# A change to a kernel

A Trainium2 kernel in raw Bass. Each change is traced through the code before it is run; then its result is given, and at the end why.

## The kernel

This version passes the check below. Parts that the changes do not touch are left out, as marked.

~~~python
import concourse.bass as bass
from concourse import mybir
from contextlib import ExitStack
def gnn_resnorm_kernel(nc, x, dst_ext, src_idx, ea10_t, ea3, ew, w1cat, fc1_w2, fc2_w2, lam,
                       cheb_wt, cheb_b, wsrc_t, bsrc, wdst_t, bdst, attn, gat_bias, out):
    fp32, i32, u8 = mybir.dt.float32, mybir.dt.int32, mybir.dt.uint8
    ALU = mybir.AluOpType
    ACT = mybir.ActivationFunctionType
    AX = mybir.AxisListType.X
    N, F = x.shape
    P = 128
    K = src_idx.shape[1]
    EP = P * K
    KF = K * F
    NONE = 200000
    EPS = 1e-5
    BIG = 1e30
    NP, NR = 125, N // 125
    ND = 10
    SPANS = ((0, 4), (4, 6), (6, 8), (8, 10))
    RC = NR // ND
    GC = 7
    KG = K // GC
    T1 = 7
    N1 = K // T1
    LC = 14
    LW = KF // LC
    H = w1cat.shape[1]
    HIN = w1cat.shape[0]
    W1C, W2C = fc1_w2.shape[1], fc2_w2.shape[1]
    WC = W1C + W2C
    S3 = 3.0 ** 0.5
    L0_ROUNDS = 10
    KC = 64
    FEW_MAX = KC
    XS_FIRST = 56
    XS_FILL = -(-(K - XS_FIRST) // (L0_ROUNDS - 1))
    EC = P * KC
    KCF = KC * F
    PACK = 32768
    L1_LINKS = 13
    node_tab = nc.dram_tensor("node_tab", [N, 2], fp32).ap()
    deg_tab = nc.dram_tensor("deg_tab", [N, 1], fp32).ap()
    out_tab = nc.dram_tensor("out_tab", [N + P, F], fp32).ap()
    few_tab = nc.dram_tensor("few_tab", [EC, F], fp32).ap()
    few_pos = nc.dram_tensor("few_pos", [EP, 1], fp32).ap()
    ids_tab = nc.dram_tensor("ids_tab", [P, 4 * K], fp32).ap()
    agg_tab = nc.dram_tensor("agg_tab", [EP, F], fp32).ap()
    x3_tab = nc.dram_tensor("x3_tab", [P, KF], fp32).ap()
    ctx = ExitStack()
    with ctx:
        def sb(name, shape, dt=fp32):
            return ctx.enter_context(nc.sbuf_tensor(name, shape, dt))
        def sem(name):
            return ctx.enter_context(nc.semaphore(name))
        gates = sb("gates", [P, K, 8])
        XS, XD, G, A, B, C = (sb(n, [P, KF]) for n in ("XS", "XD", "G", "A", "B", "C"))
        mask_f = sb("mask_f", [P, KF + 4], u8)
        U = sb("U", [P, 3 * T1 * P])
        r3 = sb("r3", [P, K * 3])
        last = sb("last", [P, K])
        m_first = sb("m_first", [P, K])
        m_last = sb("m_last", [P, K])
# ... lines 64 to 66 left out
        n3s, n3d, n2s, n2d = (norms[:, i, :] for i in range(4))
# ... lines 68 to 70 left out
        ptr = sb("ptr", [P, K], i32)
        s1, s2, s3 = (sb(n, [P, K]) for n in ("s1", "s2", "s3"))
        ident = sb("ident", [P, P])
        M = sb("M", [P, P])
        MT = sb("MT", [P, P])
        cr = sb("cr", [P, F])
        flag = sb("flag", [1, 1], i32)
        tick = sb("tick", [P, 16])
        c_bias = sb("c_bias", [P, F])
        c_attn = sb("c_attn", [P, F])
# ... lines 81 to 89 left out
        seg_last = U[:, 2360:2360 + K]
        spare = U[:, 2210:2211]
        bcm = U[:, 2220:2220 + P]
        RN = NR
# ... lines 94 to 108 left out
        MF = gt[:, 0:P]
# ... lines 110 to 117 left out
        BD = [U[:, P * i:P * (i + 1)] for i in range(5)]
        Wa, Wb, Wc = (U[:, P * i:P * (i + 1)] for i in range(5, 8))
        w1_sb = sb("w1_sb", [HIN, 2 * H])
        in48 = sb("in48", [P, 2 * T1, 48])
        vt = sb("vt", [P, 2 * T1, 3, 8])
        w2_sb = G[0:H, KF - WC:KF]
        psW = ctx.enter_context(nc.psum_tensor("psW", [P, 2, 1024], fp32))
        psH = ctx.enter_context(nc.psum_tensor("psH", [P, 1024], fp32))
        psC = ctx.enter_context(nc.psum_tensor("psC", [P, 512], fp32))
        def bank(i):
            return psW[:, i // 2, 512 * (i % 2):512 * (i % 2) + 512]
        def row(t):
            return t[:, 0:KF].rearrange("p (k f) -> p k f", f=F)
        def row_t(t):
            return t[:, 0:KF].rearrange("p (k f) -> p f k", f=F)
        def fm(t):
            return t[:, 0:KF].rearrange("p (f k) -> p f k", k=K)
        def over_f(s):
            return s.unsqueeze(2).broadcast_to([P, s.shape[1], F])
        def over_f_fm(s):
            return s.unsqueeze(1).broadcast_to([P, F, s.shape[1]])
        s_idx = sem("s_idx")
# ... lines 140 to 185 left out
        scan_done = sem("scan_done")
        carry_done = sem("carry_done")
        table_ready = sem("table_ready")
        table_stored = sem("table_stored")
        got = [sem(f"got{i}") for i in range(GC)]
        ticked = sem("ticked")
        few_zeroed = sem("few_zeroed")
        mode_ready = sem("mode_ready")
# ... lines 194 to 243 left out
        agg_v = agg_tab.rearrange("(p k) f -> p (k f)", p=P)
        sum_v = out_tab[0:N, :].rearrange("(p c r) f -> p c (r f)", p=NP, c=ND)
        node_v = deg_tab.rearrange("(p c r) w -> p c (r w)", p=NP, c=ND)
        DX = [B[0:NP, u * RC * F:(u + 1) * RC * F] for u in range(2)]
        DN = [B[0:NP, 2 * RC * F + u * RC:2 * RC * F + (u + 1) * RC] for u in range(2)]
        DS = A[0:NP, 0:RC * F]
        DQ = A[0:NP, RC * F:2 * RC * F]
        block = ctx.enter_context(nc.Block())
        @block.sync
        def _(sp):
# ... lines 254 to 277 left out
            def store_table(r):
                sp.wait_ge(table_ready, r + 1)
                sp.dma_start(agg_v, A[:]).then_inc(table_stored, 16)
# ... lines 281 to 312 left out
            def load_dense(t):
                u = t % 2
                sp.dma_start(DX[u], x_v[:, t, :]).then_inc(x_in[u], 16)
                sp.dma_start(DN[u], node_v[:, t, :]).then_inc(x_in[u], 16)
            def dense_span(w):
                sp.wait_ge(dense_go, w + 1)
                t0, t1 = SPANS[w]
                for t in range(t0, min(t0 + 2, t1)):
                    load_dense(t)
                for t in range(t0, t1):
                    if t > t0:
                        sp.wait_ge(sums_used, t)
                    sp.dma_start(DS, sum_v[:, t, :]).then_inc(sums_in, 16)
                    if t > t0:
                        sp.wait_ge(dense_ready, t)
                        sp.dma_start(out_v[:, t - 1, :], DX[(t - 1) % 2]).then_inc(dense_stored[(t - 1) % 2], 16)
                        if t + 1 < t1:
                            sp.wait_ge(dense_stored[(t - 1) % 2], 16 * ((t - 1) // 2 + 1))
                            load_dense(t + 1)
                sp.wait_ge(dense_ready, t1)
                sp.dma_start(out_v[:, t1 - 1, :], DX[(t1 - 1) % 2]).then_inc(dense_stored[(t1 - 1) % 2], 16)
            sp.wait_ge(added, 16 * K)
            dense_span(0)
            sp.wait_ge(x3_ready, 1)
            sp.dma_start(x3_tab, XD[:]).then_inc(x3_spilled, 16)
            for r in range(4):
                store_table(2 + r)
                if 1 + r < len(SPANS):
                    dense_span(1 + r)
            sp.wait_ge(xd_free, 1)
            sp.dma_start(XD[:], x3_tab).then_inc(x3_back, 16)
            sp.wait_ge(res_stored, 16 * K)
            for u in range(2):
                sp.wait_ge(dense_stored[u], 16 * (ND // 2))
        @block.gpsimd
        def _(pool):
            for j, (sm, n) in enumerate(((hist_mm, 2), (hid_ready, 1), (wts_ready, 1), (ticked, 1),
                                         (w1_used[0], 1), (w1_used[1], 1), (w2_used[0], 1), (w2_used[1], 1))):
                nc.gpsimd.memset(tick[:, j:j + 1], 0.0).then_inc(sm, n)
            nc.gpsimd.memset(blank[:, :, 0], float(NONE)).then_inc(blank_ready, 1)
            nc.gpsimd.memset(blank[:, :, 1], 0.0).then_inc(blank_ready, 1)
            nc.gpsimd.memset(ident[:], 1.0).then_inc(iota_done, 1)
            nc.gpsimd.iota(iota_i, [[1, RN]], base=0, channel_multiplier=0).then_inc(c_iota, 1)
            nc.gpsimd.iota(iota_q, [[1, P]], base=0, channel_multiplier=0).then_inc(c_iota, 1)
            nc.gpsimd.iota(node_row[:, :, 0].bitcast(i32), [[1, K]], base=0, channel_multiplier=K).then_inc(c_iota, 1)
            nc.gpsimd.iota(f_place.bitcast(i32), [[1, KC]], base=1, channel_multiplier=KC).then_inc(c_iota, 1)
            nc.gpsimd.memset(MF, 1.0).then_inc(c_far, 1)
            nc.gpsimd.iota(spare.bitcast(i32), [[1, 1]], base=N, channel_multiplier=1).then_inc(c_iota, 1)
            nc.gpsimd.memset(zeros, 0.0).then_inc(zeros_ready, 1)
            nc.gpsimd.memset(ones[:], 1.0).then_inc(iota_done, 1)
            nc.gpsimd.memset(M[:], 1.0).then_inc(iota_done, 1)
            nc.gpsimd.memset(MT[:], 1.0).then_inc(iota_done, 1)
            pool.wait_ge(iota_done, 4)
            nc.gpsimd.affine_select(ident[:], ident[:], [[-1, P]], ALU.is_equal, 0.0, base=0,
# ... lines 367 to 369 left out
            pool.wait_ge(c_far, 1)
            nc.gpsimd.affine_select(MF, MF, [[1, P]], ALU.is_gt, 0.0, base=0, channel_multiplier=-1).then_inc(c_far, 1)
            nc.gpsimd.affine_select(MT[:], MT[:], [[-1, P]], ALU.is_gt, 0.0, base=0,
                                    channel_multiplier=1).then_inc(iota_done, 1)
            def gather(dst, table, idx, bound, k, w=F):
                return nc.gpsimd.indirect_dma_start(dst[:, k * w:(k + 1) * w], None, table,
                                                    bass.IndirectOffsetOnAxis(idx[:, k:k + 1], 0),
                                                    bounds_check=bound, oob_is_err=False)
            def scatter(table, src, idx, k, w=F):
                return nc.gpsimd.indirect_dma_start(table, bass.IndirectOffsetOnAxis(idx[:, k:k + 1], 0),
                                                    src[:, k * w:(k + 1) * w], None, bounds_check=N - 1,
                                                    oob_is_err=False)
# ... lines 382 to 394 left out
            def gather_round(r, ticks):
                pool.wait_ge(ticked, r + ticks)
                pool.wait_ge(table_stored, r * 16 + 16)
                nc.gpsimd.tensor_tensor(tick[:, 8:9], ident[:, 0:1], ident[:, 0:1], ALU.add).then_inc(ticked, 1)
                for k in range(K):
                    gather(G, agg_tab, ptr, EP - 1, k).then_inc(got[k // KG], 16)
# ... lines 401 to 430 left out
            with pool.Else():
                for k in range(XS_FIRST, K):
                    gather(XS, x, src_g, N - 1, k).then_inc(xs_got, 16)
                with pool.Fori(0, L0_ROUNDS - 1) as i:
                    pool.wait_ge(ticked, i + 1)
                    pool.wait_ge(g_stored, i * 16 + 16)
                    nc.gpsimd.tensor_tensor(tick[:, 8:9], ident[:, 0:1], ident[:, 0:1], ALU.add).then_inc(ticked, 1)
                    for k in range(K):
                        gather(G, agg_tab, ptr, EP - 1, k).then_inc(g_got[k // KG], 16)
            gather_round(0, L0_ROUNDS)
            pool.wait_ge(deg_stored, 16)
            pool.wait_ge(deg_idx_ready, 2)
            for n2, idx in ((n2d, s1), (n2s, s2)):
                for k in range(K):
                    gather(n2, deg_tab, idx[:].bitcast(i32), N - 1, k, 1).then_inc(deg_got, 16)
            pool.wait_ge(table_stored, 32)
            pool.wait_ge(ids_back, 16)
            pool.wait_ge(out_zeroed, 32)
            for k in range(K):
                gather(G, agg_tab, ptr, EP - 1, k).then_inc(got[k // KG], 16)
                pool.wait_ge(merged_ready, k + 1)
                if k:
                    pool.wait_ge(added, 16 * k)
                nc.gpsimd.indirect_dma_start(out_tab, bass.IndirectOffsetOnAxis(add_to[:, k:k + 1], 0),
                                             C[:, k * F:(k + 1) * F], None, bounds_check=N + P - 1,
                                             oob_is_err=True, compute_op=ALU.add).then_inc(added, 16)
            pool.wait_ge(added, 16 * K)
            for k in range(K):
                gather(C, out_tab, dst_g, N - 1, k).then_inc(out_d_got, 16)
            pool.wait_ge(dense_go, 1)
            for k in range(K):
                gather(G, out_tab, src_g, N - 1, k).then_inc(out_s_got[k // KG], 16)
            with pool.Fori(2, 6) as r:
                gather_round(r, L0_ROUNDS - 1)
            for u in range(2):
                pool.wait_ge(dense_stored[u], 16 * (ND // 2))
            for k in range(K):
                if k % KG == 0:
                    pool.wait_ge(res_ready, k // KG + 1)
                scatter(out, A, idx_last, k).then_inc(res_stored, 16)
        @block.tensor
        def _(pe):
            pe.wait_ge(iota_done, 7)
            for t in range(2):
                pe.wait_ge(bc_ready, t + 1)
                nc.tensor.matmul(psC[:, P * t:P * (t + 1)], bcm, ident[:], start=True, stop=True).then_inc(bc_done, 1)
            def carry(q, src, matrix, width=F):
                pe.wait_ge(scan_done, q + 1)
                rhs = fm(src)[:, :, K - 1] if matrix is M else fm(src)[:, :, 0]
                nc.tensor.matmul(psC[:, 0:F], matrix[:], rhs, start=True, stop=True).then_inc(carry_done, 1)
            def carry1(q, src, lhs):
                pe.wait_ge(scan_done, q + 1)
                nc.tensor.matmul(psC[:, 0:src.shape[1]], lhs, src, start=True, stop=True).then_inc(carry_done, 1)
            carry1(0, s1[:, K - 1:K], M[:])
            carry1(1, s1[:, 0:1], MT[:])
# ... lines 486 to 490 left out
            with pe.Fori(0, K // 2) as i:
                for u in range(2):
# ... lines 493 to 495 left out
                    nc.tensor.matmul(psW[:, 0, 512:RN], hot_p[u][:, 0:P], hot_c[u][:, 512:RN], start=False,
                                     stop=False, skip_group_check=True).then_inc(hist_mm, 1)
            for o, w in ((0, 512), (512, RN - 512)):
                mm = nc.tensor.matmul(psW[:, 0, o:o + w], zb[:, 0:P], zb[:, 0:w], start=False, stop=True,
# ... lines 500 to 505 left out
            pe.wait_ge(count_ready, 1)
            nc.tensor.matmul(psC[0:1, 0:P], f_one[:, 0:1], ident[:], start=True, stop=True).then_inc(count_done, 1)
            pe.wait_ge(mode_ready, 1)
            few = pe.value_load(flag[0:1, 0:1], min_val=0, max_val=1)
# ... lines 510 to 548 left out
            with pe.Fori(0, K) as k:
                pe.wait_ge(diag_ready, k + (K + 1))
                nc.tensor.matmul(psC[:, 0:P], ones[:], diag[:], start=True, stop=True).then_inc(same_done, 1)
                pe.wait_ge(equal_ready, k + 1)
                nc.tensor.matmul(psC[:, P:P + F], B[:, 0:P], A[:, bass.ds(k * F, F)], start=True, stop=True).then_inc(merged_mm, 1)
            taken = [0]
            def linear(pairs, chunks=range(LC)):
                for c in chunks:
                    g = taken[0]
                    if g >= 4:
                        pe.wait_ge(lin_out, g - 3)
                    o = psW[:, (g // 2) % 2, 512 * (g % 2):512 * (g % 2) + LW]
                    for i, (t, w) in enumerate(pairs):
                        mm = nc.tensor.matmul(o, w, t[:, c * LW:(c + 1) * LW], start=(i == 0),
                                              stop=(i == len(pairs) - 1))
                    mm.then_inc(lin_mm, 1)
                    taken[0] += 1
            for layer in range(2):
                q = 6 + 2 * layer
                carry(q, B, M)
                pe.wait_ge(lin_in, 3 * layer + 1)
                linear([(C, Wa), (A, Wb)])
                carry(q + 1, C, M)
                pe.wait_ge(lin_in, 3 * layer + 2)
                linear([(C, Wa), (XS, Wb)])
                pe.wait_ge(lin_in, 3 * layer + 3)
                linear([(C, Wc), (XD, ident[:])])
                if layer == 1:
# ... lines 577 to 579 left out
                for g in range(GC):
                    pe.wait_ge(lin_part, layer * GC + g + 1)
                    cc = range(LC // GC * g, LC // GC * (g + 1))
                    linear([(C, Wc), (XS, ident[:])], cc)
# ... lines 584 to 592 left out
        def _(act):
            nstd = [0]
            def sqrt(t):
                act.wait_ge(var_ready, nstd[0] + 1)
                nc.scalar.activation(t, t, ACT.Sqrt).then_inc(std_ready, 1)
                nstd[0] += 1
            def sqrt_groups():
                for g in range(GC):
                    sqrt(s2[:, g * KG:(g + 1) * KG])
# ... lines 602 to 606 left out
            with act.Fori(0, N1 // 2) as i:
                for u in range(2):
                    n = i * 2 + u
                    W = (B, C)[u][:, 0:T1 * WC].rearrange("p (t w) -> p t w", w=WC)
# ... lines 611 to 626 left out
            def dense_roots(w):
                for t in range(*SPANS[w]):
                    sqrt(s1[0:NP, 0:2 * RC])
                    sqrt(s1[0:NP, 0:RC])
                    sqrt(s1[0:NP, 0:RC])
# ... lines 632 to 635 left out
            def take(dst, func, bias=None, chunks=range(LC)):
                for c in chunks:
                    g = taken[0]
                    act.wait_ge(lin_mm, g + 1)
                    o = psW[:, (g // 2) % 2, 512 * (g % 2):512 * (g % 2) + LW]
                    if bias is None:
                        nc.scalar.activation(dst[:, c * LW:(c + 1) * LW], o, func).then_inc(lin_out, 1)
                    else:
                        nc.scalar.activation(dst[:, c * LW:(c + 1) * LW], o, func, bias=bias).then_inc(lin_out, 1)
                    taken[0] += 1
# ... lines 646 to 664 left out
        def _(dve):
# ... lines 666 to 668 left out
            def link(ins):
                steps[0] += 1
                ins.then_inc(loop[2], 1)
                n = steps[0]
                dve.wait_ge(loop[2], n if loop[0] is None else loop[0] * loop[1] + n)
            nstd = [0]
            def root(ins):
                ins.then_inc(var_ready, 1)
                nstd[0] += 1
                dve.wait_ge(std_ready, nstd[0])
# ... lines 679 to 706 left out
            def fix(j, m):
                dve.wait_ge(carry_done, j + 1)
                link(v.tensor_copy(cr[:, 0:1], psC[:, 0:1]))
                link(v.scalar_tensor_tensor(s1[:], m[:], cr[:, 0:1], s1[:], ALU.mult, ALU.add))
# ... lines 711 to 728 left out
            def take_carry(q):
                dve.wait_ge(carry_done, q + 1)
                link(v.tensor_copy(cr[:], psC[:, 0:F]))
            def segment_sums(q, msg, acc, res):
                v.tensor_tensor_scan(acc[:], mask_f[:, 0:KF], msg[:], 0.0, ALU.mult, ALU.add).then_inc(scan_done, 1)
                dve.wait_ge(scan_done, q + 1)
                take_carry(q)
                for f in range(F):
                    o = v.scalar_tensor_tensor(row(res)[:, :, f], m_first[:], cr[:, f:f + 1], fm(acc)[:, f, :],
                                               ALU.mult, ALU.add)
                return o
            def spread(q, msg, acc):
                v.tensor_tensor_scan(acc[:, ::-1], mask_f[:, 1:KF + 1][:, ::-1], msg[:, ::-1], 0.0,
                                     ALU.mult, ALU.add).then_inc(scan_done, 1)
                dve.wait_ge(scan_done, q + 1)
                take_carry(q)
                for f in range(F):
                    o = v.scalar_tensor_tensor(fm(acc)[:, f, :], m_last[:], cr[:, f:f + 1], fm(acc)[:, f, :],
                                               ALU.mult, ALU.add)
                link(o)
            def group(g):
                return slice(g * KG, (g + 1) * KG), slice(g * KG * F, (g + 1) * KG * F)
            def layernorm(X, Q, ks=slice(0, K)):
                x, q = row(X)[:, ks, :], row(Q)[:, ks, :]
                link(v.tensor_reduce(s1[:, ks], x, AX, ALU.add))
                link(v.tensor_scalar(s1[:, ks], s1[:, ks], -1.0 / F, None, ALU.mult))
                link(v.tensor_tensor(x, x, over_f(s1[:, ks]), ALU.add))
                link(v.tensor_tensor(q, x, x, ALU.mult))
                link(v.tensor_reduce(s2[:, ks], q, AX, ALU.add))
                root(v.tensor_scalar(s2[:, ks], s2[:, ks], 1.0 / F, EPS, ALU.mult, ALU.add))
                link(v.reciprocal(s2[:, ks], s2[:, ks]))
                return v.tensor_tensor(x, x, over_f(s2[:, ks]), ALU.mult)
            def gathered(r, c=GC - 1):
                for g in range(c + 1) if c == GC - 1 else [c]:
                    dve.wait_ge(got[g], r * (16 * KG) + 16 * KG)
            link(v.tensor_tensor(s2[:], node_row[:, :, 0], last[:], ALU.mult))
            v.tensor_tensor_scan(s1[:, ::-1], mask_f[:, 1:K + 1][:, ::-1], s2[:, ::-1], 0.0,
                                 ALU.mult, ALU.add).then_inc(scan_done, 1)
            dve.wait_ge(scan_done, 2)
            fix(1, m_last)
            link(v.tensor_copy(seg_last, s1[:]))
            link(v.tensor_scalar(s3[:].bitcast(i32), srcf, 1.0 / RN, None, ALU.mult))
            link(v.tensor_copy(s2[:], s3[:].bitcast(i32)))
            link(v.scalar_tensor_tensor(s1[:], s2[:], float(-RN), srcf, ALU.mult, ALU.add))
            for test, by in ((ALU.is_lt, -1.0), (ALU.is_ge, 1.0)):
# ... lines 774 to 787 left out
            with dve.Fori(0, K) as k:
                loop[0], loop[1] = k, 1
                v.tensor_scalar(diag[:], ident[:], srcf[:, bass.ds(k, 1)], None, ALU.mult).then_inc(diag_ready, 1)
                dve.wait_ge(same_done, k + 1)
                link(v.scalar_tensor_tensor(bcm, psC[:, 0:P], srcf[:, bass.ds(k, 1)], MF, ALU.is_equal, ALU.mult,
# ... lines 793 to 823 left out
                def packed(value, out, out_col=None):
                    link(v.tensor_tensor(s1[:], kb, value, ALU.add))
                    link(v.tensor_tensor(s1[:], s1[:], live[:], ALU.mult))
                    top()
                    link(v.tensor_copy(fi, f_key))
                    if out_col is not None:
                        link(v.tensor_scalar(f_next.bitcast(i32), fi, 15, None, ALU.arith_shift_right))
                        link(v.tensor_copy(out_col, f_next.bitcast(i32)))
                    link(v.tensor_scalar(fi, fi, PACK - 1, None, ALU.bitwise_and))
                    link(v.tensor_copy(out, fi))
                def top():
                    for j in range(KC // 8):
                        link(v.max(f_key[:, 8 * j:8 * j + 8], s1[:]))
                        if j < KC // 8 - 1:
                            link(v.match_replace(s1[:], f_key[:, 8 * j:8 * j + 8], s1[:], 0.0))
                def index(out, value, where, shift=0.0):
                    link(v.scalar_tensor_tensor(ff, value, shift - NONE, where, ALU.add, ALU.mult))
                    link(v.tensor_scalar(out.bitcast(i32), ff, float(NONE), None, ALU.add))
# ... lines 842 to 900 left out
                def f_fm(t):
                    return t.rearrange("p (f k) -> p f k", k=KC)
                def f_rt(t):
                    return t.rearrange("p (k f) -> p f k", f=F)
# ... lines 905 to 943 left out
            with dve.Else():
# ... lines 945 to 952 left out
                PASS = 2 + 2 * GC
# ... lines 954 to 997 left out
            PR = G[:, 0:T1 * 96 * 8].rearrange("p (t u w) -> p t u w", u=96, w=8)
            PF = G[:, 0:T1 * 96 * 8].rearrange("p (g u w) -> p g w u", u=16, w=8)
# ... lines 1000 to 1005 left out
            with dve.Fori(0, N1 // 2) as i:
# ... lines 1007 to 1020 left out
                for u in range(2):
                    W = (B, C)[u][:, 0:T1 * WC].rearrange("p (t w) -> p t w", w=WC)
# ... lines 1023 to 1048 left out
                for u in range(2):
                    W = (B, C)[u][:, 0:T1 * WC].rearrange("p (t w) -> p t w", w=WC)
# ... lines 1051 to 1106 left out
            Q = DQ.rearrange("p (r f) -> p r f", f=F)
            S = DS.rearrange("p (r f) -> p r f", f=F)
            z1, z4 = s1[0:NP, 0:RC], s1[0:NP, RC:2 * RC]
            z2, z3 = s2[0:NP, 0:RC], s3[0:NP, 0:RC]
            def wide(z):
                return z.unsqueeze(2).broadcast_to([NP, RC, F])
            def dense_span(w):
                v.tensor_copy(cr[:, 0:1], c_bias[:, 0:1]).then_inc(dense_go, 1)
                for t in range(*SPANS[w]):
                    X = DX[t % 2].rearrange("p (r f) -> p r f", f=F)
                    deg = DN[t % 2]
                    def centre():
                        link(v.tensor_reduce(z1, X, AX, ALU.add))
                        link(v.tensor_scalar(z1, z1, -1.0 / F, None, ALU.mult))
                        link(v.tensor_tensor(X, X, wide(z1), ALU.add))
                    def squares():
                        link(v.tensor_tensor(Q, X, X, ALU.mult))
                        link(v.tensor_reduce(z2, Q, AX, ALU.add))
                    dve.wait_ge(x_in[t % 2], 32 * (t // 2 + 1))
                    centre()
                    squares()
                    link(v.tensor_scalar(z2, z2, 1.0 / F, None, ALU.mult))
                    link(v.tensor_scalar(z1, z2, 1.21, EPS, ALU.mult, ALU.add))
                    link(v.reciprocal(z1, z1))
                    link(v.tensor_scalar(z1, z1, 1.21, None, ALU.mult))
                    link(v.tensor_tensor(z2, z2, z1, ALU.mult))
                    link(v.tensor_scalar(z3, z2, EPS, None, ALU.add))
                    link(v.reciprocal(z3, z3))
                    link(v.tensor_tensor(z1, z1, z3, ALU.mult))
                    link(v.tensor_scalar(z4, deg, 1.0, None, ALU.add))
                    link(v.reciprocal(z4, z4))
                    root(v.tensor_scalar(z3, z4, 1.0, None, ALU.add))
                    link(v.tensor_tensor(z1, z1, z3, ALU.mult))
                    link(v.tensor_tensor(X, X, wide(z1), ALU.mult))
                    dve.wait_ge(sums_in, 16 * (t + 1))
                    link(v.tensor_tensor(S, S, wide(z4), ALU.mult))
                    v.tensor_tensor(X, X, S, ALU.add).then_inc(sums_used, 1)
                    dve.wait_ge(sums_used, t + 1)
                    for layer in (2, 3):
                        centre()
                        squares()
                        root(v.tensor_scalar(z1, z2, 1.0 / F, EPS, ALU.mult, ALU.add))
                        link(v.reciprocal(z1, z1))
                        o = v.tensor_tensor(X, X, wide(z1), ALU.mult)
                        if layer == 2:
                            link(o)
                            link(v.tensor_tensor(X, X, c_bias[0:NP, :].unsqueeze(1).broadcast_to([NP, RC, F]), ALU.add))
                    o.then_inc(dense_ready, 1)
                    dve.wait_ge(dense_ready, t + 1)
            def dense_out(w):
                t1 = SPANS[w][1]
                for u in range(2):
                    dve.wait_ge(dense_stored[u], 16 * ((t1 + 1 - u) // 2))
            def own_row(X, T, own, n, ks, cs):
                link(v.tensor_tensor(row(T)[:, ks, :], row(X)[:, ks, :], over_f(n[:, ks]), ALU.mult))
                link(v.tensor_tensor(T[:, cs], T[:, cs], own[:, cs], ALU.add))
                link(v.tensor_tensor(row(T)[:, ks, :], row(T)[:, ks, :], over_f(n[:, ks]), ALU.mult))
                link(v.tensor_tensor(X[:, cs], X[:, cs], T[:, cs], ALU.add))
                return layernorm(X, T, ks)
            dense_span(0)
            dense_out(0)
            dve.wait_ge(out_d_got, 16 * K)
            own_row(XD, B, C, n2d, slice(0, K), slice(0, KF)).then_inc(x3_ready, 1)
            dve.wait_ge(x3_ready, 1)
            for g in range(GC):
                ks, cs = group(g)
                dve.wait_ge(out_s_got[g], 16 * KG)
                link(own_row(XS, B, G, n2s, ks, cs))
                link(v.tensor_tensor(fm(A)[:, :, ks], row_t(XS)[:, :, ks], over_f_fm(n3s[:, ks]), ALU.mult))
            dve.wait_ge(s_wts, 16 * 20)
            link(v.tensor_tensor(Wa, BD[0], BD[2], ALU.subtract))
            link(v.scalar_tensor_tensor(Wb, BD[2], rm2, BD[1], ALU.mult, ALU.add))
            link(v.tensor_scalar(Wc, BD[2], nre2, None, ALU.mult))
            for layer in range(2):
                r = 2 + 2 * layer
                q = 6 + 2 * layer
                n = 4 * LC * layer
                m = 3 * layer
                segment_sums(q, A, B, A).then_inc(table_ready, 1)
                dve.wait_ge(table_ready, r + 1)
                link(v.scalar_tensor_tensor(row(B), row(A), nre, over_f(n3d), ALU.mult, ALU.mult))
                link(v.scalar_tensor_tensor(B[:], XD[:], rm1, B[:], ALU.mult, ALU.add))
                link(v.transpose(C[:], XD[:]))
                dve.wait_ge(table_stored, 16 * (r + 1))
                v.transpose(A[:], B[:]).then_inc(lin_in, 1)
                dve.wait_ge(lin_in, m + 1)
                dve.wait_ge(lin_out, n + LC)
                dense_span(1 + 2 * layer)
                dense_out(1 + 2 * layer)
                for g in range(GC):
                    ks, cs = group(g)
                    gathered(r, g)
                    link(v.scalar_tensor_tensor(row(B)[:, ks, :], row(G)[:, ks, :], nre, over_f(n3live[:, ks]),
                                                ALU.mult, ALU.mult))
                    link(v.scalar_tensor_tensor(B[:, cs], XS[:, cs], rm1, B[:, cs], ALU.mult, ALU.add))
                    link(v.tensor_tensor(fm(A)[:, :, ks], row_t(B)[:, :, ks], over_f_fm(n3s[:, ks]), ALU.mult))
                segment_sums(q + 1, A, C, A).then_inc(table_ready, 1)
                dve.wait_ge(table_ready, r + 2)
                link(v.transpose(C[:], XS[:]))
                v.transpose(XS[:], B[:]).then_inc(lin_in, 1)
                dve.wait_ge(lin_in, m + 2)
                link(v.tensor_tensor(row(B), row(A), over_f(n3d), ALU.mult))
                dve.wait_ge(lin_out, n + 2 * LC)
                v.transpose(C[:], B[:]).then_inc(lin_in, 1)
                dve.wait_ge(lin_in, m + 3)
                dve.wait_ge(lin_out, n + 3 * LC)
                if layer == 0:
                    link(v.transpose(XD[:], B[:]))
                    dve.wait_ge(table_stored, 16 * (r + 2))
                    dense_span(2)
                    dense_out(2)
                else:
                    dve.wait_ge(lin_out, n + 4 * LC)
                    link(v.transpose(XD[:], C[:]))
                    dve.wait_ge(table_stored, 16 * (r + 2))
                    link(v.tensor_tensor(fm(A), row_t(XD), over_f_fm(last[:]), ALU.mult))
                    spread(10, A, XD)
                for g in range(GC + 1):
                    if g < GC:
                        ks, cs = group(g)
# ... lines 1227 to 1229 left out
                    if g and layer == 0:
                        ks, cs = group(g - 1)
                        dve.wait_ge(lin_out, n + 3 * LC + LC // GC * g)
                        link(v.transpose(XS[:, cs], B[:, cs]))
                        link(v.tensor_tensor(fm(A)[:, :, ks], row_t(XS)[:, :, ks], over_f_fm(n3s[:, ks]), ALU.mult))
                    if g and layer == 1:
                        ks, cs = group(g - 1)
                        dve.wait_ge(lin_out, n + 4 * LC + 2 * (LC // GC) * g)
                        e = fm(XD)[:, :, ks]
                        link(v.transpose(XS[:, cs], A[:, cs]))
                        link(v.tensor_tensor(e, e, row_t(XS)[:, :, ks], ALU.add))
                        link(v.scalar_tensor_tensor(e, e, 0.2, e, ALU.mult, ALU.max))
                        link(v.tensor_tensor(e, e, c_attn[:].unsqueeze(2).broadcast_to([P, F, KG]), ALU.mult))
                        o = v.tensor_reduce(s3[:, ks], e.rearrange("p f k -> p k f"), AX, ALU.add)
                        if g < GC:
                            link(o)
            o.then_inc(xd_free, 1)
            dve.wait_ge(xd_free, 1)
            q = 10
            msk = mask_f[:, 0:K]
            link(v.tensor_scalar(s1[:], msk, BIG, -BIG, ALU.mult, ALU.add))
            link(v.tensor_tensor_scan(s2[:], s1[:], s3[:], -BIG, ALU.add, ALU.max))
            v.tensor_copy(A[:, 0:P], s2[:, K - 1:K].broadcast_to([P, P])).then_inc(scan_done, 1)
            link(v.tensor_scalar(A[:, P:2 * P], MT[:], BIG, -BIG, ALU.mult, ALU.add))
            dve.wait_ge(carry_done, q + 2)
# ... lines 1255 to 1257 left out
            link(v.scalar_tensor_tensor(s1[:], m_first[:], cr[:, 0:1], s1[:], ALU.mult, ALU.add))
            link(v.tensor_tensor(s2[:], s2[:], s1[:], ALU.max))
            link(v.tensor_tensor(s2[:], s2[:], last[:], ALU.mult))
            v.tensor_tensor_scan(s1[:, ::-1], mask_f[:, 1:K + 1][:, ::-1], s2[:, ::-1], 0.0,
                                 ALU.mult, ALU.add).then_inc(scan_done, 1)
            dve.wait_ge(scan_done, q + 3)
            fix(q + 2, m_last)
            v.tensor_tensor(s2[:], s3[:], s1[:], ALU.subtract).then_inc(ex_in, 1)
            dve.wait_ge(ex_out, 1)
            v.tensor_tensor_scan(s1[:], msk, s2[:], 0.0, ALU.mult, ALU.add).then_inc(scan_done, 1)
            dve.wait_ge(scan_done, q + 4)
            fix(q + 3, m_first)
            link(v.tensor_scalar(s1[:], s1[:], 1e-6, None, ALU.max))
            link(v.reciprocal(s3[:], s1[:]))
            link(v.tensor_tensor(fm(A), row_t(XS), over_f_fm(s2[:]), ALU.mult))
            link(segment_sums(q + 4, A, B, A))
            dve.wait_ge(x3_back, 16)
            for g in range(GC):
                ks, cs = group(g)
# ... lines 1277 to 1281 left out
def kernel(x, src, dst, edge_attr_10, edge_attr_3, edge_weight, L1_gnn_fc1_w1, L1_gnn_fc1_w2, L1_gnn_fc2_w1,
# ... lines 1283 to 1287 left out
    P, E = 128, src.shape[0]
    K = -(-E // P)
    pad = P * K - E
    def padded(a, value):
        a = np.asarray(a)
        return np.concatenate([a, np.full((pad,) + a.shape[1:], value, a.dtype)])
    def tiles(a, value):
        return np.ascontiguousarray(padded(a, value).reshape(P, -1))
# ... lines 1296 to 1319 left out
    aps = [nc.dram_tensor(f"in_{n}", a.shape, mybir.dt.from_np(a.dtype), kind="ExternalInput").ap()
           for n, a in arrays.items()]
    out = nc.dram_tensor("out_rows", x.shape, mybir.dt.float32, kind="ExternalOutput").ap()
# ... lines 1323 to 1326 left out
~~~

## The check

Each version is built for the chip and then run in the instruction-level simulator with its race detector on. The run must end, and the outputs must be finite and agree with the reference within bounds. A version can fail by a data race, a semaphore race, a deadlock, NaN or inf, wrong values, a read of memory that it has not written, or a refusal by the build. The simulator fills memory that was never written with NaN and refuses most reads of bytes that still belong to an earlier tile.

## Change 1, to the kernel above

~~~diff
--- before.py
+++ after.py
@@ -46,6 +46,7 @@
     few_pos = nc.dram_tensor("few_pos", [EP, 1], fp32).ap()
     ids_tab = nc.dram_tensor("ids_tab", [P, 4 * K], fp32).ap()
     agg_tab = nc.dram_tensor("agg_tab", [EP, F], fp32).ap()
+    agg_odd = nc.dram_tensor("agg_odd", [EP, F], fp32).ap()
     x3_tab = nc.dram_tensor("x3_tab", [P, KF], fp32).ap()
     ctx = ExitStack()
     with ctx:
@@ -74,6 +75,7 @@
         M = sb("M", [P, P])
         MT = sb("MT", [P, P])
         cr = sb("cr", [P, F])
+        idx_head = sb("idx_head", [P, 1], i32)
         flag = sb("flag", [1, 1], i32)
         tick = sb("tick", [P, 16])
         c_bias = sb("c_bias", [P, F])
@@ -120,6 +122,12 @@
         w1_sb = sb("w1_sb", [HIN, 2 * H])
         in48 = sb("in48", [P, 2 * T1, 48])
         vt = sb("vt", [P, 2 * T1, 3, 8])
+        in_flat = in48[:].rearrange("p t u -> p (t u)")
+        head = in_flat[:, 0:K]
+        head_g = in_flat[:, K:K + GC * F]
+        head_row = in_flat[:, K + GC * F:K + GC * F + F]
+        goes_on = in_flat[:, 456:456 + 50].bitcast(u8)
+        group_on = in_flat[:, 508:508 + GC]
         w2_sb = G[0:H, KF - WC:KF]
         psW = ctx.enter_context(nc.psum_tensor("psW", [P, 2, 1024], fp32))
         psH = ctx.enter_context(nc.psum_tensor("psH", [P, 1024], fp32))
@@ -132,6 +140,12 @@
             return t[:, 0:KF].rearrange("p (k f) -> p f k", f=F)
         def fm(t):
             return t[:, 0:KF].rearrange("p (f k) -> p f k", k=K)
+        def blk(t):
+            return t[:, 0:KF].rearrange("p (g f j) -> p g f j", f=F, j=KG)
+        def row_b(t):
+            return t[:, 0:KF].rearrange("p (g j f) -> p g f j", f=F, j=KG)
+        def over_b(s):
+            return s.rearrange("p (g j) -> p g j", j=KG).unsqueeze(2).broadcast_to([P, GC, F, KG])
         def over_f(s):
             return s.unsqueeze(2).broadcast_to([P, s.shape[1], F])
         def over_f_fm(s):
@@ -187,6 +201,10 @@
         carry_done = sem("carry_done")
         table_ready = sem("table_ready")
         table_stored = sem("table_stored")
+        part_ready = sem("part_ready")
+        part_stored = sem("part_stored")
+        head_ready = sem("head_ready")
+        head_put = sem("head_put")
         got = [sem(f"got{i}") for i in range(GC)]
         ticked = sem("ticked")
         few_zeroed = sem("few_zeroed")
@@ -336,7 +354,11 @@
             sp.wait_ge(x3_ready, 1)
             sp.dma_start(x3_tab, XD[:]).then_inc(x3_spilled, 16)
             for r in range(4):
-                store_table(2 + r)
+                for g in range(GC):
+                    sp.wait_ge(part_ready, r * GC + g + 1)
+                    gs = slice(g * KG * F, (g + 1) * KG * F)
+                    table = (agg_tab, agg_odd)[r % 2].rearrange("(p k) f -> p (k f)", p=P)
+                    sp.dma_start(table[:, gs], A[:, gs]).then_inc(part_stored, 16)
                 if 1 + r < len(SPANS):
                     dense_span(1 + r)
             sp.wait_ge(xd_free, 1)
@@ -460,8 +482,19 @@
             pool.wait_ge(dense_go, 1)
             for k in range(K):
                 gather(G, out_tab, src_g, N - 1, k).then_inc(out_s_got[k // KG], 16)
-            with pool.Fori(2, 6) as r:
-                gather_round(r, L0_ROUNDS - 1)
+            with pool.Fori(0, 2) as layer:
+                for u, table in enumerate((agg_tab, agg_odd)):
+                    pool.wait_ge(ticked, layer * 4 + (L0_ROUNDS + 1 + 2 * u))
+                    pool.wait_ge(part_stored, layer * (32 * GC) + 16 * GC * (u + 1))
+                    pool.wait_ge(head_ready, layer * 2 + (u + 1))
+                    nc.gpsimd.tensor_tensor(tick[:, 8:9], ident[:, 0:1], ident[:, 0:1], ALU.add).then_inc(ticked, 1)
+                    nc.gpsimd.indirect_dma_start(table, bass.IndirectOffsetOnAxis(idx_head[:, 0:1], 0), head_row,
+                                                 None, bounds_check=EP - 1, oob_is_err=False).then_inc(head_put, 16)
+                    pool.wait_ge(ticked, layer * 4 + (L0_ROUNDS + 2 + 2 * u))
+                    pool.wait_ge(head_put, layer * 32 + 16 * (u + 1))
+                    nc.gpsimd.tensor_tensor(tick[:, 8:9], ident[:, 0:1], ident[:, 0:1], ALU.add).then_inc(ticked, 1)
+                    for k in range(K):
+                        gather(G, table, ptr, EP - 1, k).then_inc(got[k // KG], 16)
             for u in range(2):
                 pool.wait_ge(dense_stored[u], 16 * (ND // 2))
             for k in range(K):
@@ -476,7 +509,10 @@
                 nc.tensor.matmul(psC[:, P * t:P * (t + 1)], bcm, ident[:], start=True, stop=True).then_inc(bc_done, 1)
             def carry(q, src, matrix, width=F):
                 pe.wait_ge(scan_done, q + 1)
-                rhs = fm(src)[:, :, K - 1] if matrix is M else fm(src)[:, :, 0]
+                if q < 6:
+                    rhs = fm(src)[:, :, K - 1] if matrix is M else fm(src)[:, :, 0]
+                else:
+                    rhs = blk(src)[:, GC - 1, :, KG - 1] if matrix is M else blk(src)[:, 0, :, 0]
                 nc.tensor.matmul(psC[:, 0:F], matrix[:], rhs, start=True, stop=True).then_inc(carry_done, 1)
             def carry1(q, src, lhs):
                 pe.wait_ge(scan_done, q + 1)
@@ -565,7 +601,7 @@
                     taken[0] += 1
             for layer in range(2):
                 q = 6 + 2 * layer
-                carry(q, B, M)
+                carry(q, (C, G)[layer], M)
                 pe.wait_ge(lin_in, 3 * layer + 1)
                 linear([(C, Wa), (A, Wb)])
                 carry(q + 1, C, M)
@@ -767,6 +803,10 @@
             dve.wait_ge(scan_done, 2)
             fix(1, m_last)
             link(v.tensor_copy(seg_last, s1[:]))
+            link(v.tensor_tensor(s2[:], m_first[:], last[:], ALU.mult))
+            link(v.tensor_reduce(cr[:, 0:1], s2[:], AX, ALU.max))
+            link(v.scalar_tensor_tensor(s2[:, 0:1], seg_last[:, 0:1], float(-NONE), cr[:, 0:1], ALU.add, ALU.mult))
+            link(v.tensor_scalar(idx_head[:], s2[:, 0:1], float(NONE), None, ALU.add))
             link(v.tensor_scalar(s3[:].bitcast(i32), srcf, 1.0 / RN, None, ALU.mult))
             link(v.tensor_copy(s2[:], s3[:].bitcast(i32)))
             link(v.scalar_tensor_tensor(s1[:], s2[:], float(-RN), srcf, ALU.mult, ALU.add))
@@ -1163,6 +1203,38 @@
                 link(v.tensor_tensor(row(T)[:, ks, :], row(T)[:, ks, :], over_f(n[:, ks]), ALU.mult))
                 link(v.tensor_tensor(X[:, cs], X[:, cs], T[:, cs], ALU.add))
                 return layernorm(X, T, ks)
+            v.tensor_tensor(head, m_first[:], last[:], ALU.mult)
+            link(v.tensor_copy(goes_on[:, 0:K + 1], mask_f[:, 0:K + 1]))
+            link(v.tensor_copy(group_on, goes_on[:, 0:K].rearrange("p (g j) -> p g j", j=KG)[:, :, 0]))
+            link(v.tensor_copy(blk(mask_f), over_b(goes_on[:, 0:K])))
+            link(v.memset(blk(mask_f)[:, :, :, 0], 0))
+            def sum_group(msg, acc, g):
+                gs = group(g)[1]
+                if g:
+                    link(v.scalar_tensor_tensor(blk(msg)[:, g, :, 0], blk(acc)[:, g - 1, :, KG - 1],
+                                                group_on[:, g:g + 1], blk(msg)[:, g, :, 0], ALU.mult, ALU.add))
+                return v.tensor_tensor_scan(acc[:, gs], mask_f[:, gs], msg[:, gs], 0.0, ALU.mult, ALU.add)
+            def put_group(q, msg, acc, tmp, g):
+                o = sum_group(msg, acc, g)
+                if g < GC - 1:
+                    link(o)
+                else:
+                    o.then_inc(scan_done, 1)
+                    dve.wait_ge(scan_done, q + 1)
+                v.tensor_copy(row_b(msg)[:, g], blk(acc)[:, g]).then_inc(part_ready, 1)
+                link(v.tensor_tensor(blk(tmp)[:, g], blk(acc)[:, g], over_b(head)[:, g], ALU.mult))
+                link(v.tensor_reduce(head_g[:, g * F:(g + 1) * F], blk(tmp)[:, g], AX, ALU.add))
+                if g == GC - 1:
+                    link(v.tensor_reduce(head_row, head_g.rearrange("p (g f) -> p f g", f=F), AX, ALU.add))
+                    take_carry(q)
+                    v.tensor_tensor(head_row, head_row, cr[:], ALU.add).then_inc(head_ready, 1)
+                    dve.wait_ge(head_ready, q - 5)
+            def mend(q):
+                dve.wait_ge(part_stored, 16 * GC * (q - 5))
+                for f in range(F):
+                    o = v.scalar_tensor_tensor(row(A)[:, :, f], m_first[:], cr[:, f:f + 1], row(A)[:, :, f],
+                                               ALU.mult, ALU.add)
+                link(o)
             dense_span(0)
             dense_out(0)
             dve.wait_ge(out_d_got, 16 * K)
@@ -1172,7 +1244,8 @@
                 ks, cs = group(g)
                 dve.wait_ge(out_s_got[g], 16 * KG)
                 link(own_row(XS, B, G, n2s, ks, cs))
-                link(v.tensor_tensor(fm(A)[:, :, ks], row_t(XS)[:, :, ks], over_f_fm(n3s[:, ks]), ALU.mult))
+                link(v.tensor_tensor(blk(A)[:, g], row_b(XS)[:, g], over_b(n3s)[:, g], ALU.mult))
+                put_group(6, A, C, G, g)
             dve.wait_ge(s_wts, 16 * 20)
             link(v.tensor_tensor(Wa, BD[0], BD[2], ALU.subtract))
             link(v.scalar_tensor_tensor(Wb, BD[2], rm2, BD[1], ALU.mult, ALU.add))
@@ -1182,12 +1255,10 @@
                 q = 6 + 2 * layer
                 n = 4 * LC * layer
                 m = 3 * layer
-                segment_sums(q, A, B, A).then_inc(table_ready, 1)
-                dve.wait_ge(table_ready, r + 1)
+                mend(q)
                 link(v.scalar_tensor_tensor(row(B), row(A), nre, over_f(n3d), ALU.mult, ALU.mult))
                 link(v.scalar_tensor_tensor(B[:], XD[:], rm1, B[:], ALU.mult, ALU.add))
                 link(v.transpose(C[:], XD[:]))
-                dve.wait_ge(table_stored, 16 * (r + 1))
                 v.transpose(A[:], B[:]).then_inc(lin_in, 1)
                 dve.wait_ge(lin_in, m + 1)
                 dve.wait_ge(lin_out, n + LC)
@@ -1199,12 +1270,12 @@
                     link(v.scalar_tensor_tensor(row(B)[:, ks, :], row(G)[:, ks, :], nre, over_f(n3live[:, ks]),
                                                 ALU.mult, ALU.mult))
                     link(v.scalar_tensor_tensor(B[:, cs], XS[:, cs], rm1, B[:, cs], ALU.mult, ALU.add))
-                    link(v.tensor_tensor(fm(A)[:, :, ks], row_t(B)[:, :, ks], over_f_fm(n3s[:, ks]), ALU.mult))
-                segment_sums(q + 1, A, C, A).then_inc(table_ready, 1)
-                dve.wait_ge(table_ready, r + 2)
+                    link(v.tensor_tensor(blk(A)[:, g], row_b(B)[:, g], over_b(n3s)[:, g], ALU.mult))
+                    put_group(q + 1, A, C, G, g)
                 link(v.transpose(C[:], XS[:]))
                 v.transpose(XS[:], B[:]).then_inc(lin_in, 1)
                 dve.wait_ge(lin_in, m + 2)
+                mend(q + 1)
                 link(v.tensor_tensor(row(B), row(A), over_f(n3d), ALU.mult))
                 dve.wait_ge(lin_out, n + 2 * LC)
                 v.transpose(C[:], B[:]).then_inc(lin_in, 1)
@@ -1212,15 +1283,29 @@
                 dve.wait_ge(lin_out, n + 3 * LC)
                 if layer == 0:
                     link(v.transpose(XD[:], B[:]))
-                    dve.wait_ge(table_stored, 16 * (r + 2))
                     dense_span(2)
                     dense_out(2)
                 else:
                     dve.wait_ge(lin_out, n + 4 * LC)
                     link(v.transpose(XD[:], C[:]))
-                    dve.wait_ge(table_stored, 16 * (r + 2))
-                    link(v.tensor_tensor(fm(A), row_t(XD), over_f_fm(last[:]), ALU.mult))
-                    spread(10, A, XD)
+                    link(v.tensor_tensor(blk(A), row_b(XD), over_b(last[:]), ALU.mult))
+                    for g in reversed(range(GC)):
+                        gs = group(g)[1]
+                        if g < GC - 1:
+                            link(v.scalar_tensor_tensor(blk(A)[:, g, :, KG - 1], blk(XD)[:, g + 1, :, 0],
+                                                        group_on[:, g + 1:g + 2], blk(A)[:, g, :, KG - 1],
+                                                        ALU.mult, ALU.add))
+                        o = v.tensor_tensor_scan(XD[:, gs][:, ::-1], mask_f[:, gs.start + 1:gs.stop + 1][:, ::-1],
+                                                 A[:, gs][:, ::-1], 0.0, ALU.mult, ALU.add)
+                        if g:
+                            link(o)
+                    o.then_inc(scan_done, 1)
+                    dve.wait_ge(scan_done, 11)
+                    take_carry(10)
+                    for f in range(F):
+                        o = v.scalar_tensor_tensor(blk(XD)[:, :, f, :], m_last[:].rearrange("p (g j) -> p g j", j=KG),
+                                                   cr[:, f:f + 1], blk(XD)[:, :, f, :], ALU.mult, ALU.add)
+                    link(o)
                 for g in range(GC + 1):
                     if g < GC:
                         ks, cs = group(g)
@@ -1231,13 +1316,14 @@
                         ks, cs = group(g - 1)
                         dve.wait_ge(lin_out, n + 3 * LC + LC // GC * g)
                         link(v.transpose(XS[:, cs], B[:, cs]))
-                        link(v.tensor_tensor(fm(A)[:, :, ks], row_t(XS)[:, :, ks], over_f_fm(n3s[:, ks]), ALU.mult))
+                        link(v.tensor_tensor(blk(A)[:, g - 1], row_b(XS)[:, g - 1], over_b(n3s)[:, g - 1], ALU.mult))
+                        put_group(q + 2, A, G, C, g - 1)
                     if g and layer == 1:
                         ks, cs = group(g - 1)
                         dve.wait_ge(lin_out, n + 4 * LC + 2 * (LC // GC) * g)
-                        e = fm(XD)[:, :, ks]
+                        e = blk(XD)[:, g - 1]
                         link(v.transpose(XS[:, cs], A[:, cs]))
-                        link(v.tensor_tensor(e, e, row_t(XS)[:, :, ks], ALU.add))
+                        link(v.tensor_tensor(e, e, row_b(XS)[:, g - 1], ALU.add))
                         link(v.scalar_tensor_tensor(e, e, 0.2, e, ALU.mult, ALU.max))
                         link(v.tensor_tensor(e, e, c_attn[:].unsqueeze(2).broadcast_to([P, F, KG]), ALU.mult))
                         o = v.tensor_reduce(s3[:, ks], e.rearrange("p f k -> p k f"), AX, ALU.add)
@@ -1246,7 +1332,7 @@
             o.then_inc(xd_free, 1)
             dve.wait_ge(xd_free, 1)
             q = 10
-            msk = mask_f[:, 0:K]
+            msk = goes_on[:, 0:K]
             link(v.tensor_scalar(s1[:], msk, BIG, -BIG, ALU.mult, ALU.add))
             link(v.tensor_tensor_scan(s2[:], s1[:], s3[:], -BIG, ALU.add, ALU.max))
             v.tensor_copy(A[:, 0:P], s2[:, K - 1:K].broadcast_to([P, P])).then_inc(scan_done, 1)
@@ -1258,7 +1344,7 @@
             link(v.scalar_tensor_tensor(s1[:], m_first[:], cr[:, 0:1], s1[:], ALU.mult, ALU.add))
             link(v.tensor_tensor(s2[:], s2[:], s1[:], ALU.max))
             link(v.tensor_tensor(s2[:], s2[:], last[:], ALU.mult))
-            v.tensor_tensor_scan(s1[:, ::-1], mask_f[:, 1:K + 1][:, ::-1], s2[:, ::-1], 0.0,
+            v.tensor_tensor_scan(s1[:, ::-1], goes_on[:, 1:K + 1][:, ::-1], s2[:, ::-1], 0.0,
                                  ALU.mult, ALU.add).then_inc(scan_done, 1)
             dve.wait_ge(scan_done, q + 3)
             fix(q + 2, m_last)
@@ -1269,8 +1355,19 @@
             fix(q + 3, m_first)
             link(v.tensor_scalar(s1[:], s1[:], 1e-6, None, ALU.max))
             link(v.reciprocal(s3[:], s1[:]))
-            link(v.tensor_tensor(fm(A), row_t(XS), over_f_fm(s2[:]), ALU.mult))
-            link(segment_sums(q + 4, A, B, A))
+            link(v.tensor_tensor(blk(A), row_b(XS), over_b(s2[:]), ALU.mult))
+            for g in range(GC):
+                o = sum_group(A, B, g)
+                if g < GC - 1:
+                    link(o)
+            o.then_inc(scan_done, 1)
+            dve.wait_ge(scan_done, q + 5)
+            take_carry(q + 4)
+            for f in range(F):
+                o = v.scalar_tensor_tensor(row(A)[:, :, f].rearrange("p (g j) -> p g j", j=KG),
+                                           m_first[:].rearrange("p (g j) -> p g j", j=KG), cr[:, f:f + 1],
+                                           blk(B)[:, :, f, :], ALU.mult, ALU.add)
+            link(o)
             dve.wait_ge(x3_back, 16)
             for g in range(GC):
                 ks, cs = group(g)
~~~

### Trace

1. Hunks, in order.
 - New DRAM table `agg_odd`; new `idx_head` [P,1] i32.
 - Views `head`, `head_g`, `head_row`, `goes_on`, `group_on` over `in48`.
 - Layout helpers `blk`, `row_b`, `over_b`.
 - Semaphores `part_ready`, `part_stored`, `head_ready`, `head_put`.
 - SP: seven group stores per round, alternating `agg_tab` and `agg_odd`.
 - Pool: `Fori(0, 2)` with a scatter of `head_row`, then gathers from the alternating table.
 - PE: `carry` reads `blk` positions for q >= 6; source is C or G.
 - DVE: `idx_head` computed early; `mask_f` rewritten in group order; `sum_group`, `put_group`, `mend` replace `segment_sums`; the reverse spread and final sum are done per group.

2. Shapes. The constants fit K = 196, F = 32: KG = 28, KF = 6272, LW = 448. `in48` has 2*7*48 = 672 words. `head` is 0..195, `head_g` 196..419, `head_row` 420..451, `goes_on` 456..505 (200 bytes, 197 needed), `group_on` 508..514. Nothing overlaps. The setup of the inputs is not printed, so K and F are inferred. SBUF grows by one small tensor; the total cannot be formed.

3. Is `in48` free when `head` is written? It belongs to the edge loop (`Fori(0, N1 // 2)`), whose body is partly left out. The write comes after that loop on DVE, and no printed later line uses `in48` under its own name. The hidden lines decide the rest.

4. Mask. `goes_on` copies the first K+1 bytes of the old layout before `mask_f` is overwritten, linked. Then position (g,f,j) receives goes_on[g*28+j], and j=0 is cleared. Forward scan of group 0: each feature restarts at j=0. Group 1: `blk(msg)[:, 1, :, 0]` receives acc[0,f,27] times `group_on[1]`, so a continuing segment continues. Group 6 does the same from group 5. In reverse, element j takes the mask at j+1; j=27 takes the next feature's j=0, which is 0. The last group takes index KF, untouched by `blk(mask_f)`, as the old full reverse scan did. Later printed reads of `msk` and the reverse scalar scan now use `goes_on`. Lines 1255 to 1257 are left out.

5. Operands. `over_b` gives strides (28, 0, 1) and `row_b` gives (896, 1, 32): three free dims. The Trainium skill puts the partitions in dim 0 and gives `s3s3d3_tt` three 3-D patterns, with the channel count carried separately, so three free dims fit. u8 to fp32 copies are conversions on DVE, and `group_on[:, g:g+1]` is a [P,1] scalar.

6. Does the scattered row complete the table? `put_group` stores the local sum without the carry. `head` is 1 at the last edge of the partition's first segment. `head_row` = sum(head*acc) + cr, which is the full sum there. `idx_head` = (seg_last - NONE)*has + NONE: the row of that last edge, or 200000, beyond EP-1 and skipped. A partition entirely inside one segment has no such edge and is skipped. Valid indices lie in different partitions' rows, so none repeats. `idx_head` is built from `seg_last` after its linked copy; `s2` and `cr` are free at that point and `s2` is rewritten afterwards.

7. Pool counts. Ticks: 1 initially, 10 after nine rounds, 11 after `gather_round(0, 10)`. The loop waits 11, 12, 13, 14, then 15 to 18, and each wait equals the increments so far. `part_stored`: 112, 224, 336, 448. `head_ready`: 1, 2, 3, 4. `head_put`: 16, 32, 48, 64. The stores finish before the scatter, and the scatter before the gathers. These are completion waits, as the skill demands for a DMA that reads what another wrote.

8. SP order against DVE. r=0 parts are posted in the XS loop before layer 0; then SP enters `dense_span(1)`, and DVE opens it after `mend(6)`, which needs only 112. r=1 parts follow that span; `mend(7)` waits 224 before `dense_span(2)`. r=2 parts follow that span; `mend(8)` waits 336; span 3; r=3 parts; `mend(9)` waits 448. No cycle appears.

9. The `table_stored` waits are removed; A must not change under a store. In `put_group` each copy into `row_b(msg)[:, g]` touches only group g, and later groups write their own ranges. The first rewrite of all of A is in `mend`, after 112*(q-5). From span 1 on, `dense_span`'s DS and DQ in A also come after a `mend`. Covered.

10. Is `cr` preserved until `mend`? `dense_span` writes `cr[:, 0:1]`. Between take_carry and `mend` stand the Wa/Wb/Wc set-up (6), two transposes (7), the layer turn (8) and two transposes (9). No dense span is among them.

11. Buffers for acc and tmp. XS loop: G's group g is read by `own_row` first, then used as tmp; C is idle after `x3_ready`. Middle loop: G group g has been read into B, and C's PE readers finished at `lin_out` n+LC. Layer 0 end: acc is G and tmp is C for group g-1, after `lin_out` n+3LC+2g, which covers PE's reading of C's chunks. Lines 1227 to 1229 are left out, but they handle group g, one ahead. The next gather into G waits `head_ready`, which follows `carry_done`; PE's read of G for carry 8 is thus ordered too.

12. Does a pool scatter read `head_row` while DVE rewrites it? The next write is at g=6 of the next round, after `gathered` on gathers that Pool issued only after `head_put`. The same chain protects agg_tab: r=2 stores follow DVE's waits on every round-2 gather. `agg_odd` is first written at r=1, and every gathered row is written before it is read.

13. PE sequence. `carry(6, C)`, `carry(7, C)`, `carry(8, G)`, `carry(9, C)` wait `scan_done` 7 to 10, one increment per q, on the last group only. The reverse gives 11, and the final sum waits q+5 = 15. psC is rewritten only after DVE's linked copy and later scan. Carry 10 and 14 sit in left-out lines; if they call `carry`, they get the `blk` indices matching XD and B.

14. Reverse spread. A is filled from XD with a link before XD is overwritten from group 6 down; the bridge adds XD[g+1,f,0] times `group_on[g+1]`. The `m_last` correction uses the same group layout, and `e = blk(XD)[:, g-1]` pairs with `row_b(XS)[:, g-1]`, both [P,32,28]. Final sum: B in `blk` goes to A in row order with `m_first` split alike; the scans have finished reading A.

15. Weighing. No fault was followed to failure. Skipped gather rows leave finite leftovers in G, and the printed use multiplies G by `n3live`, as before. The riskiest access is the scatter of `head_row` into a table just stored in seven parts, closed by the `part_stored` and `head_put` waits. Residual doubt lies in hidden users of `in48` and of the old mask layout. A pass is the forecast.

Verdict before the run: it passes the check (chance of passing: 80 in 100).

### Result

The version passed the check.

## Why change 1 passed

A near version failed with a data race:

~~~text
RaceCondition: Single-core race (core 0)
WRITE(agg_tab) without proper synchronization with prior op READ(agg_tab) that updates got5 to 1136, but this WRITE only waited on got5 >= 896. Both are SDMA packets (numbered per (queue, engine) ring, over the whole run, in the order their producers registered them): prior is packet #3143 on SWDGE queue 0 (qPoolDynamic) engine 3; current is packets on HWDGE queue of SP (qSPDynamicHW) engines 0,1,2,3,4,5,6,7,8,9,10,11,12,13,14,15 (#121 on engine 0): different DMA queues, and nothing but a waited semaphore orders packets across queues. Remedy: wait the earlier DMA's semaphore before issuing the [cut]
[cut]
~~~

From that version to this one:

~~~diff
--- before.py
+++ after.py
@@ -47,4 +47,5 @@
     ids_tab = nc.dram_tensor("ids_tab", [P, 4 * K], fp32).ap()
     agg_tab = nc.dram_tensor("agg_tab", [EP, F], fp32).ap()
+    agg_odd = nc.dram_tensor("agg_odd", [EP, F], fp32).ap()
     x3_tab = nc.dram_tensor("x3_tab", [P, KF], fp32).ap()
     ctx = ExitStack()
@@ -357,5 +358,6 @@
                     sp.wait_ge(part_ready, r * GC + g + 1)
                     gs = slice(g * KG * F, (g + 1) * KG * F)
-                    sp.dma_start(agg_v[:, gs], A[:, gs]).then_inc(part_stored, 16)
+                    table = (agg_tab, agg_odd)[r % 2].rearrange("(p k) f -> p (k f)", p=P)
+                    sp.dma_start(table[:, gs], A[:, gs]).then_inc(part_stored, 16)
                 if 1 + r < len(SPANS):
                     dense_span(1 + r)
@@ -481,16 +483,17 @@
             for k in range(K):
                 gather(G, out_tab, src_g, N - 1, k).then_inc(out_s_got[k // KG], 16)
-            with pool.Fori(0, 4) as r:
-                pool.wait_ge(ticked, r * 2 + (L0_ROUNDS + 1))
-                pool.wait_ge(part_stored, r * (16 * GC) + 16 * GC)
-                pool.wait_ge(head_ready, r + 1)
-                nc.gpsimd.tensor_tensor(tick[:, 8:9], ident[:, 0:1], ident[:, 0:1], ALU.add).then_inc(ticked, 1)
-                nc.gpsimd.indirect_dma_start(agg_tab, bass.IndirectOffsetOnAxis(idx_head[:, 0:1], 0), head_row, None,
-                                             bounds_check=EP - 1, oob_is_err=False).then_inc(head_put, 16)
-                pool.wait_ge(ticked, r * 2 + (L0_ROUNDS + 2))
-                pool.wait_ge(head_put, r * 16 + 16)
-                nc.gpsimd.tensor_tensor(tick[:, 8:9], ident[:, 0:1], ident[:, 0:1], ALU.add).then_inc(ticked, 1)
-                for k in range(K):
-                    gather(G, agg_tab, ptr, EP - 1, k).then_inc(got[k // KG], 16)
+            with pool.Fori(0, 2) as layer:
+                for u, table in enumerate((agg_tab, agg_odd)):
+                    pool.wait_ge(ticked, layer * 4 + (L0_ROUNDS + 1 + 2 * u))
+                    pool.wait_ge(part_stored, layer * (32 * GC) + 16 * GC * (u + 1))
+                    pool.wait_ge(head_ready, layer * 2 + (u + 1))
+                    nc.gpsimd.tensor_tensor(tick[:, 8:9], ident[:, 0:1], ident[:, 0:1], ALU.add).then_inc(ticked, 1)
+                    nc.gpsimd.indirect_dma_start(table, bass.IndirectOffsetOnAxis(idx_head[:, 0:1], 0), head_row,
+                                                 None, bounds_check=EP - 1, oob_is_err=False).then_inc(head_put, 16)
+                    pool.wait_ge(ticked, layer * 4 + (L0_ROUNDS + 2 + 2 * u))
+                    pool.wait_ge(head_put, layer * 32 + 16 * (u + 1))
+                    nc.gpsimd.tensor_tensor(tick[:, 8:9], ident[:, 0:1], ident[:, 0:1], ALU.add).then_inc(ticked, 1)
+                    for k in range(K):
+                        gather(G, table, ptr, EP - 1, k).then_inc(got[k // KG], 16)
             for u in range(2):
                 pool.wait_ge(dense_stored[u], 16 * (ND // 2))
~~~

The weakest place is the table reuse between rounds. In the middle loop, DVE calls `gathered(r, g)` and then `put_group`. For g below GC - 1, `gathered` waits only on `got[g]`, so `part_ready` can release SP's store of an early group while Pool's gathers for later groups are still reading the table.

The near version stored to `agg_v`, that is `agg_tab`, in every round. Its message fits this: the WRITE had waited on got5 only to 896, while the READ takes got5 to 1136. With KG = 28 each round adds 448 to each `got` semaphore, so 896 is two finished rounds and 1136 is the 15th of group 5's gathers in the third, which is the first trip of the new Pool loop. The blamed store is therefore likely an r = 1 group store.

Here `(agg_tab, agg_odd)[r % 2]` sends those stores to `agg_odd`, while the first gathers read `agg_tab`. `agg_tab` returns at r = 2, after DVE's `gathered(r, GC - 1)` has waited on all seven `got` semaphores. The rule is the message's, that only a waited semaphore orders packets across queues, and the skill's DMA page agrees. Reuse of `agg_odd` at r = 3 rests partly on left-out lines.

On a chip. No chip run of this version is shown, and a pass in the simulator leaves that open.

The trace in hindsight. The forecast was right. Step 12 decided it: "r=2 stores follow DVE's waits on every round-2 gather" is the order that makes `agg_tab` reusable. It did not state the matching danger, r = 1 stores during the new Pool loop's first round of gathers, which here the second table removes. Step 15 instead named the scatter of `head_row` as riskiest. Step 12 also did not trace r = 3 stores against the earlier `agg_odd` gathers. Steps 3, 4, 11 and 13 leaned on left-out lines: users of `in48`, readers of the old mask, group g's handling, and carries 10 and 14. The pass settles these doubts for the simulated run.

To carry over. When whole-table stores are split into groups released by per-group gather waits, check whether an early group's store can hit the table that later groups' gathers still read. If two tables alternate, check that every gather from one has been waited on before its next store.
